# Ordering of the GpSimd constant setup in the first stage, and its wait for the stage-3 constant loads

A Trainium2 kernel in raw Bass, reviewed for correctness before it was run.

## The reference

~~~python
import numpy as np
import jax
import jax.numpy as jnp
def _softmax(x, axis=-1):
    return jax.nn.softmax(x, axis=axis)
def _gelu(x):
    return jax.nn.gelu(x, approximate=True)
def _silu(x):
    return jax.nn.silu(x)
def _sigmoid(x):
    return jax.nn.sigmoid(x)
def _layernorm(x, axis=-1, eps=1e-05):
    m = jnp.mean(x, axis=axis, keepdims=True)
    v = jnp.var(x, axis=axis, keepdims=True)
    return (x - m) / jnp.sqrt(v + eps)
def _scatter_add(tgt, idx, src, axis=0):
    return tgt.at[idx].add(src)
def _segment_sum(src, seg, n):
    return jax.ops.segment_sum(src, seg, n)
kernel_name = 'mk_audio_tower_d1_tok_audfeat512_r4_b992f4'
def setup_inputs(seed: int=0):
    np.random.seed(seed)
    _w = jnp.asarray
    def _rec_inputs():
        import jax
        import jax.numpy as jnp
        _rk = jax.random.key(seed)
        x = 7.22013e-05 + 1.00017 * jax.random.normal(jax.random.fold_in(_rk, 1), (16, 750, 128), jnp.float32)
        return x
    x = _rec_inputs()
    def _L0_tok_setup():
        import jax, jax.numpy as jnp
        import numpy as np
        H = 8
        TOP_FRAC = 0.2
        EPS = 1e-05
        def _layernorm(x, g, b):
            mu = jnp.mean(x, axis=-1, keepdims=True)
            var = jnp.mean((x - mu) ** 2, axis=-1, keepdims=True)
            return (x - mu) * jax.lax.rsqrt(var + EPS) * g + b
        key = jax.random.key(seed)
        ks = jax.random.split(key, 8)
        B, L, D, F = (8, 512, 128, 512)
        s = 0.02
        return {'x': jax.random.normal(ks[0], (B, L, D), jnp.float32), 'q_w': jax.random.normal(ks[1], (D, D), jnp.float32) * s, 'q_b': jnp.zeros((D,), jnp.float32), 'k_w': jax.random.normal(ks[2], (D, D), jnp.float32) * s, 'k_b': jnp.zeros((D,), jnp.float32), 'v_w': jax.random.normal(ks[3], (D, D), jnp.float32) * s, 'v_b': jnp.zeros((D,), jnp.float32), 'o_w': jax.random.normal(ks[4], (D, D), jnp.float32) * s, 'o_b': jnp.zeros((D,), jnp.float32), 'ln1_g': jnp.ones((D,), jnp.float32), 'ln1_b': jnp.zeros((D,), jnp.float32), 'f1_w': jax.random.normal(ks[5], (D, F), jnp.float32) * s, 'f1_b': jnp.zeros((F,), jnp.float32), 'f2_w': jax.random.normal(ks[6], (F, D), jnp.float32) * s, 'f2_b': jnp.zeros((D,), jnp.float32), 'ln2_g': jnp.ones((D,), jnp.float32), 'ln2_b': jnp.zeros((D,), jnp.float32), 'conv_w': jax.random.normal(ks[7], (D, D, 3), jnp.float32) * s, 'conv_b': jnp.zeros((D,), jnp.float32)}
    _L0_tok_all = _L0_tok_setup()
    _L0_tok_in = {k: v for k, v in _L0_tok_all.items() if k in ('q_w', 'q_b', 'k_w', 'k_b', 'v_w', 'v_b', 'o_w', 'o_b', 'ln1_g', 'ln1_b', 'f1_w', 'f1_b', 'f2_w', 'f2_b', 'ln2_g', 'ln2_b', 'conv_w', 'conv_b')}
    del _L0_tok_all
    def _L0_attn_setup():
        import jax, jax.numpy as jnp
        import numpy as np
        B, S, D = (8, 512, 128)
        key = jax.random.key(seed)
        k1, k2 = jax.random.split(key)
        lstm_out = jax.random.normal(k1, (B, S, D), dtype=jnp.float32)
        limit = float(np.sqrt(6.0 / (D + D)))
        attention_weights = jax.random.uniform(k2, (D, D), dtype=jnp.float32, minval=-limit, maxval=limit)
        return {'lstm_out': lstm_out, 'attention_weights': attention_weights}
    _L0_attn_all = _L0_attn_setup()
    _L0_attn_in = {k: v for k, v in _L0_attn_all.items() if k in ('attention_weights',)}
    del _L0_attn_all
    def _L0_ffn_setup():
        import jax, jax.numpy as jnp
        import numpy as np
        B, S, D = (8, 1024, 128)
        H = 512
        O = 128
        E = 8
        TOP_K = 1
        key = jax.random.key(seed)
        ks = jax.random.split(key, 8)
        sc = 0.02
        return {'x': jax.random.normal(ks[0], (B, S, D), dtype=jnp.float32), 'Wr': jax.random.normal(ks[1], (D, E), dtype=jnp.float32) * sc, 'br': jnp.zeros((E,), dtype=jnp.float32), 'W1': jax.random.normal(ks[2], (E, D, H), dtype=jnp.float32) * sc, 'b1': jnp.zeros((E, H), dtype=jnp.float32), 'W2': jax.random.normal(ks[3], (E, H, O), dtype=jnp.float32) * sc, 'b2': jnp.zeros((E, O), dtype=jnp.float32)}
    _L0_ffn_all = _L0_ffn_setup()
    _L0_ffn_in = {k: v for k, v in _L0_ffn_all.items() if k in ('Wr', 'br', 'W1', 'b1', 'W2', 'b2')}
    del _L0_ffn_all
    return {'x': x, 'L0_tok_q_w': _L0_tok_in['q_w'], 'L0_tok_q_b': _L0_tok_in['q_b'], 'L0_tok_k_w': _L0_tok_in['k_w'], 'L0_tok_k_b': _L0_tok_in['k_b'], 'L0_tok_v_w': _L0_tok_in['v_w'], 'L0_tok_v_b': _L0_tok_in['v_b'], 'L0_tok_o_w': _L0_tok_in['o_w'], 'L0_tok_o_b': _L0_tok_in['o_b'], 'L0_tok_ln1_g': _L0_tok_in['ln1_g'], 'L0_tok_ln1_b': _L0_tok_in['ln1_b'], 'L0_tok_f1_w': _L0_tok_in['f1_w'], 'L0_tok_f1_b': _L0_tok_in['f1_b'], 'L0_tok_f2_w': _L0_tok_in['f2_w'], 'L0_tok_f2_b': _L0_tok_in['f2_b'], 'L0_tok_ln2_g': _L0_tok_in['ln2_g'], 'L0_tok_ln2_b': _L0_tok_in['ln2_b'], 'L0_tok_conv_w': _L0_tok_in['conv_w'], 'L0_tok_conv_b': _L0_tok_in['conv_b'], 'L0_attn_attention_weights': _L0_attn_in['attention_weights'], 'L0_ffn_Wr': _L0_ffn_in['Wr'], 'L0_ffn_br': _L0_ffn_in['br'], 'L0_ffn_W1': _L0_ffn_in['W1'], 'L0_ffn_b1': _L0_ffn_in['b1'], 'L0_ffn_W2': _L0_ffn_in['W2'], 'L0_ffn_b2': _L0_ffn_in['b2']}
def reference(x, L0_tok_q_w, L0_tok_q_b, L0_tok_k_w, L0_tok_k_b, L0_tok_v_w, L0_tok_v_b, L0_tok_o_w, L0_tok_o_b, L0_tok_ln1_g, L0_tok_ln1_b, L0_tok_f1_w, L0_tok_f1_b, L0_tok_f2_w, L0_tok_f2_b, L0_tok_ln2_g, L0_tok_ln2_b, L0_tok_conv_w, L0_tok_conv_b, L0_attn_attention_weights, L0_ffn_Wr, L0_ffn_br, L0_ffn_W1, L0_ffn_b1, L0_ffn_W2, L0_ffn_b2):
    import jax
    import jax.numpy as jnp
    def _L0_tok_ref(x, q_w, q_b, k_w, k_b, v_w, v_b, o_w, o_b, ln1_g, ln1_b, f1_w, f1_b, f2_w, f2_b, ln2_g, ln2_b, conv_w, conv_b):
        import jax, jax.numpy as jnp
        import numpy as np
        H = 8
        TOP_FRAC = 0.2
        EPS = 1e-05
        def _layernorm(x, g, b):
            mu = jnp.mean(x, axis=-1, keepdims=True)
            var = jnp.mean((x - mu) ** 2, axis=-1, keepdims=True)
            return (x - mu) * jax.lax.rsqrt(var + EPS) * g + b
        B, L, D = x.shape
        hd = D // H
        scale = hd ** (-0.5)
        k_top = max(1, int(L * TOP_FRAC))
        def split_heads(t):
            return t.reshape(B, L, H, hd).transpose(0, 2, 1, 3)
        q = split_heads(x @ q_w + q_b)
        k = split_heads(x @ k_w + k_b)
        v = split_heads(x @ v_w + v_b)
        q_norm = jnp.sum(q * q, axis=-1)
        _, top_idx = jax.lax.top_k(q_norm, k_top)
        bi = jnp.arange(B)[:, None, None]
        hi = jnp.arange(H)[None, :, None]
        mask = jnp.zeros((B, H, L), bool).at[bi, hi, top_idx].set(True)
        q = q * mask[..., None]
        scores = jnp.einsum('bhld,bhmd->bhlm', q, k) * scale
        probs = jax.nn.softmax(scores, axis=-1)
        attn = jnp.einsum('bhlm,bhmd->bhld', probs, v)
        attn = attn.transpose(0, 2, 1, 3).reshape(B, L, D)
        attn_out = attn @ o_w + o_b
        h1 = _layernorm(x + attn_out, ln1_g, ln1_b)
        ff = jax.nn.relu(h1 @ f1_w + f1_b) @ f2_w + f2_b
        h2 = _layernorm(h1 + ff, ln2_g, ln2_b)
        fused = h2 + attn_out
        y = fused.transpose(0, 2, 1)
        y = jax.lax.conv_general_dilated(y, conv_w, window_strides=(1,), padding=[(1, 1)], dimension_numbers=('NCH', 'OIH', 'NCH')) + conv_b[None, :, None]
        y = jax.nn.relu(y)
        y = y.reshape(B, D, L // 2, 2).max(axis=-1)
        return y.transpose(0, 2, 1)
    def _L0_attn_ref(lstm_out, attention_weights):
        import jax, jax.numpy as jnp
        import numpy as np
        B, S, D = (8, 512, 128)
        proj = jnp.einsum('bsd,de->bse', lstm_out, attention_weights)
        scores = jnp.tanh(jnp.einsum('bsd,btd->bst', proj, lstm_out))
        attn = jax.nn.softmax(scores, axis=-1)
        return jnp.einsum('bst,btd->bsd', attn, lstm_out)
    def _L0_ffn_ref(x, Wr, br, W1, b1, W2, b2):
        import jax, jax.numpy as jnp
        import numpy as np
        B, S, D = (8, 1024, 128)
        H = 512
        O = 128
        E = 8
        TOP_K = 1
        b, s, d = x.shape
        xf = x.reshape(-1, d)
        router_logits = xf @ Wr + br
        topk_logits, topk_idx = jax.lax.top_k(router_logits, TOP_K)
        topk_gates = jax.nn.softmax(topk_logits, axis=1)
        out = jnp.zeros((xf.shape[0], O), dtype=x.dtype)
        for k in range(TOP_K):
            idx_k = topk_idx[:, k]
            gate_k = topk_gates[:, k:k + 1]
            for e in range(E):
                h = jax.nn.relu(xf @ W1[e] + b1[e])
                oe = h @ W2[e] + b2[e]
                mask = (idx_k == e)[:, None]
                out = out + jnp.where(mask, gate_k * oe, 0.0)
        return out.reshape(b, s, O)
    h = _L0_tok_ref(x, L0_tok_q_w, L0_tok_q_b, L0_tok_k_w, L0_tok_k_b, L0_tok_v_w, L0_tok_v_b, L0_tok_o_w, L0_tok_o_b, L0_tok_ln1_g, L0_tok_ln1_b, L0_tok_f1_w, L0_tok_f1_b, L0_tok_f2_w, L0_tok_f2_b, L0_tok_ln2_g, L0_tok_ln2_b, L0_tok_conv_w, L0_tok_conv_b)
    h = h + _L0_attn_ref(_layernorm(h, axis=-1), L0_attn_attention_weights)
    h = h + _L0_ffn_ref(_layernorm(h, axis=-1), L0_ffn_Wr, L0_ffn_br, L0_ffn_W1, L0_ffn_b1, L0_ffn_W2, L0_ffn_b2)
    return h
_drawn_inputs = setup_inputs
def setup_inputs(seed=0):
    import zlib
    import numpy as np
    out = dict(_drawn_inputs(seed))
    spreads = {'L0_tok_q_b': (0.0, 0.8),
     'L0_tok_k_b': (0.0, 0.8),
     'L0_tok_v_b': (0.0, 0.1),
     'L0_tok_o_b': (0.0, 0.1),
     'L0_tok_ln1_g': (1.0, 0.2),
     'L0_tok_ln1_b': (0.0, 0.1),
     'L0_tok_f1_b': (0.0, 0.1),
     'L0_tok_f2_b': (0.0, 0.1),
     'L0_tok_ln2_g': (1.0, 0.2),
     'L0_tok_ln2_b': (0.0, 0.1),
     'L0_tok_conv_b': (0.0, 0.1),
     'L0_ffn_br': (0.0, 0.1),
     'L0_ffn_b1': (0.0, 0.1),
     'L0_ffn_b2': (0.0, 0.1)}
    factors = {'L0_tok_q_w': 8.0, 'L0_tok_k_w': 8.0, 'L0_tok_v_w': 6.892}
    for name, (base, spread) in spreads.items():
        noise = np.random.default_rng([zlib.crc32(name.encode()), seed]).standard_normal(out[name].shape)
        drawn = base * np.exp(spread * noise) if base else spread * noise
        out[name] = jnp.asarray(drawn.astype(out[name].dtype))
    for name, factor in factors.items():
        out[name] = (out[name] * factor).astype(out[name].dtype)
    return out
~~~

## The kernel before

This version failed with a data race:

~~~text
RaceCondition: Serialization hazard (Pool instruction with Q7 core 6 writing SBUF partitions 96-111 then Pool instruction with Q7 core 0 writing SBUF partitions 96-111): the earlier instruction is Pool instruction #7 and engine Pool is only synchronized with Pool instructions through #4 when the current instruction issues; two Q7 cores both reading, or both writing, the same 16 SBUF partitions at the same time can corrupt data and hang the Pool engine (seen on trn2 hardware). Make the Pool engine wait for the earlier instruction's completion before it issues the current one.
Earlier instruction:
I-135 :  PL Memset out=[dt.float32@v_pad_set:[[1536, 125], [1, 1536]]] mode=Const constant=0  update:S[const_set]++1
Current instruction:
I-136 :  PL Memset out=[dt.bfloat16@kT_set+576000:[[6000, 3], [1, 6000]]] mode=Const constant=49024  update:S[const_set]++1
~~~

Parts that the change does not touch are left out, as marked.

~~~python
from contextlib import ExitStack
import concourse.bass as bass
from concourse import mybir
import numpy as np
F32 = mybir.dt.float32
BF16 = mybir.dt.bfloat16
I32 = mybir.dt.int32
ALU = mybir.AluOpType
ACT = mybir.ActivationFunctionType
AX = mybir.AxisListType
NB, L, D = 16, 750, 128
H = 8
HD = D // H
SCALE = float(HD) ** -0.5
K_TOP = max(1, int(L * 0.2))
EPS = 1e-5
FF = 512
TT = 125
NT = L // TT
HALF = L // 2
NG = NB * H
JT = 76
NJ = 2 * JT
PARTS = 6
KR = PARTS * HD
S = L // 2
ST = S // TT
NTILE = NB * ST
E = 8
EH = 512
BLK = 128
ROUNDER = 1.5 * 2.0 ** 23
CUTS = 4
NBLK = (NB * S) // BLK + E
assert NT * TT == L and ST * TT == S and K_TOP + 2 == NJ and NG == 128
COLS = ["o_b", "ln1_g", "ln1_b", "f2_b", "ln2_g", "ln2_b", "conv_b", "f1_b0", "f1_b1", "f1_b2", "f1_b3"]
# ... lines 37 to 54 left out
def stage3_tensors(sb):
    return {
# ... lines 57 to 61 left out
        "cw": sb("conv_taps", [D, 3, D]),
        "cols": sb("feature_cols", [D, len(COLS)]),
        "center": sb("center", [D, D]),
        "mean": sb("mean", [D, D]),
        "ident_bf": sb("ident_bf", [128, 128], BF16),
        "iota": sb("iota_f", [TT, NJ]),
        "iota_bf": sb("iota_bf", [TT, NJ], BF16),
        "slot_id": sb("slot_id", [JT, 2]),
        "eps": sb("eps", [D, 1]),
        "v_pad": sb("v_pad", [TT, NT, H, 32]),
        "kT": sb("kT", [KR + 3, H, L], BF16),
        "att": sb("att", [JT, 512]),
        "attp": sb("attp", [JT, 3, 512], BF16),
        "fu": sb("fu", [D, L + 2]),
    }
def stage3_loads(c, io):
    rows = {n: io[n].rearrange("(a n) -> a n", a=1).to_broadcast([TT, D]) for n in ("L0_tok_k_b", "L0_tok_v_b")}
    return [(c["wkv"][:, 0:D], io["L0_tok_k_w"]), (c["wkv"][:, D:2 * D], io["L0_tok_v_w"]),
            (c["kvb"][:, 0:D], rows["L0_tok_k_b"]), (c["kvb"][:, D:2 * D], rows["L0_tok_v_b"]),
            (c["wo"][:, :], io["L0_tok_o_w"]), (c["f1"][:, :], io["L0_tok_f1_w"]),
            (c["f2"][:, :, :], io["L0_tok_f2_w"].rearrange("(c p) d -> p c d", p=128)),
            (c["cw"][:, :, :], io["conv_w"]), (c["cols"][:, :], io["cols"]), (c["center"][:, :], io["c_center"]),
            (c["iota"][:, :], io["c_iota"].to_broadcast([TT, NJ])), (c["slot_id"][:, :], io["c_slot_id"])]
def norms_and_ranks(nc, t, io):
    BUFS = 4
    with ExitStack() as ctx:
        def sb(name, shape, dt=F32):
            return ctx.enter_context(nc.sbuf_tensor(name, shape, dt))
        def sem(name):
            return ctx.enter_context(nc.semaphore(name))
        wq = sb("wq", [D, D])
        qb = sb("qb_rows", [TT, D])
        x_in = [sb(f"x_in1{p}", [TT, NT, D]) for p in range(BUFS)]
        xT = [sb(f"xT1{p}", [D, L]) for p in range(2)]
        q_sb = [sb(f"q_sb{p}", [TT, NT * D]) for p in range(BUFS)]
        sq = [sb(f"sq{p}", [TT, NT * D]) for p in range(2)]
        qn_tok = sb("qn_tok", [TT, NT, NG])
        qn = sb("qn", [NG, L])
        top8 = sb("top8", [NG, 8])
        ones = sb("ones_row", [NG, L])
        count = sb("count", [NG, L])
        rank = sb("rank", [NG, L])
        rank_bf = sb("rank_bf", [NG, L], BF16)
        xT_ps = [ctx.enter_context(nc.psum_tensor(f"xT_ps{p}", [D, 2, 512], F32)) for p in range(2)]
        q_ps = [ctx.enter_context(nc.psum_tensor(f"q_ps{p}", [D, 2, 512], F32)) for p in range(2)]
        w_loaded = sem("w_loaded")
        const_loaded = sem("const_loaded")
        const_here = sem("const_here")
        const_set = sem("const_set")
        x_loaded = [sem(f"x_loaded1{p}") for p in range(BUFS)]
        xT_done = sem("xT_done1")
        xT_ready = sem("xT_ready1")
        q_done = sem("q_done")
        q_ready = sem("q_ready")
        q_stored = [sem(f"q_stored{p}") for p in range(BUFS)]
        sq_ready = sem("sq_ready")
        norm_ready = sem("norm_ready")
        norms_turned = sem("norms_turned")
        top = sem("top_step")
        ranks_ready = sem("ranks_ready")
        ranks_turned = sem("ranks_turned")
        ranks_out = sem("ranks_out")
        x_v = io["x"].rearrange("b (n p) d -> b p n d", p=TT)
        with nc.Block() as block:
            @block.sync
            def _(sp):
                sp.dma_start(t["ident"][:, :], io["c_ident"]).then_inc(w_loaded, 16)
                sp.dma_start(wq[:, :], io["L0_tok_q_w"]).then_inc(w_loaded, 16)
                sp.dma_start(qb[:, :], io["L0_tok_q_b"].rearrange("(a n) -> a n", a=1).to_broadcast([TT, D])).then_inc(w_loaded, 16)
                def load(b, p, j):
                    wait_before(sp, xT_done, b - BUFS + 1)
                    sp.dma_start(x_in[p][:, :, :], x_v[bass.ds(b, 1), :, :, :].rearrange("b p n d -> (b p) n d")).then_inc(x_loaded[p], 16)
                rounds(sp, [(3, load)], NB, BUFS, 2)
                loads = stage3_loads(t["stage3"], io)
                for dst, src in loads:
                    sp.dma_start(dst, src).then_inc(const_loaded, 16)
                sp.wait_ge(const_loaded, 16 * len(loads))
                sp.sem_inc(const_here, 1)
                sp.wait_ge(ranks_ready, 1)
                sp.dma_start(io["rank_rows"], rank_bf[:, :]).then_inc(ranks_out, 16)
                sp.wait_ge(ranks_out, 16)
            @block.gpsimd
            def _(pool):
                c = t["stage3"]
                pool.memset(c["mean"][:, :], 1.0 / D).then_inc(const_set, 1)
                pool.memset(c["eps"][:, :], EPS).then_inc(const_set, 1)
                pool.memset(c["v_pad"][:, :, :, :], 0.0).then_inc(const_set, 1)
                pool.memset(c["kT"][KR:KR + 3, :, :], -1.0).then_inc(const_set, 1)
                pool.memset(c["fu"][:, :], 0.0).then_inc(const_set, 1)
                for k in range(3):
                    pool.memset(c["attp"][:, k, :], 0.0).then_inc(const_set, 1)
                pool.memset(c["att"][:, :], 0.0).then_inc(const_set, 1)
                pool.wait_ge(const_set, 9)
                for odd in range(2):
                    pool.memset(c["v_pad"][:, :, odd:H:2, HD * (1 - odd):HD * (1 - odd) + 1], 1.0).then_inc(const_set, 1)
                pool.wait_ge(const_here, 1)
                pool.tensor_copy(c["iota_bf"][:, :], c["iota"][:, :]).then_inc(const_set, 1)
                pool.wait_ge(w_loaded, 48)
                pool.tensor_copy(c["ident_bf"][:, :], t["ident"][:, :]).then_inc(const_set, 1)
                pool.wait_ge(const_set, 13)
            @block.tensor
            def _(pe):
                pe.wait_ge(w_loaded, 48)
                def turn_x(b, p, j):
                    pe.wait_ge(x_loaded[p], 16 * j + 16)
                    for n in range(NT):
                        mm = pe.transpose(xT_ps[p % 2][:, n // 3, (n % 3) * TT:(n % 3 + 1) * TT],
                                          x_in[p][:, n, :], t["ident"][0:TT, 0:TT])
                    mm.then_inc(xT_done, 1)
                def project(b, p, j):
                    pe.wait_ge(xT_ready, b + 1)
                    wait_before(pe, q_ready, b - 1)
                    for n in range(NT):
                        mm = pe.matmul(q_ps[p % 2][0:TT, n // 3, (n % 3) * D:(n % 3 + 1) * D],
                                       xT[p % 2][:, n * TT:(n + 1) * TT], wq[:, :], start=True, stop=True)
                    mm.then_inc(q_done, 1)
                rounds(pe, [(1, turn_x), (0, project)], NB, BUFS, 2)
                pe.wait_ge(norm_ready, NB)
                for n in range(NT):
                    mm = pe.transpose(xT_ps[0][:, n // 3, (n % 3) * TT:(n % 3 + 1) * TT], qn_tok[:, n, :],
                                      t["ident"][0:TT, 0:TT])
                mm.then_inc(norms_turned, 1)
                pe.wait_ge(ranks_ready, 1)
                for n in range(NT):
                    mm = pe.transpose(q_ps[0][0:TT, n // 3, (n % 3) * NG:(n % 3 + 1) * NG], rank[:, n * TT:(n + 1) * TT],
                                      t["ident"][:, :])
                mm.then_inc(ranks_turned, 1)
            @block.scalar
            def _(act):
                act.preload_act_table_set("natural_log_exp_and_others")
                for p in range(BUFS):
                    act.sem_inc(q_stored[p], 16)
                def take_xT(b, p, j):
                    act.wait_ge(xT_done, b + 1)
                    act.activation(xT[p % 2][:, :].rearrange("p (a c) -> p a c", a=2), xT_ps[p % 2][:, :, 0:HALF],
                                   ACT.Copy).then_inc(xT_ready, 1)
                def square(b, p, j):
                    act.wait_ge(q_ready, b + 1)
                    wait_before(act, norm_ready, b - 1)
                    act.activation(sq[p % 2][:, :], q_sb[p][:, :], ACT.Square).then_inc(sq_ready, 1)
                    act.dma_start(io["q_rows"][bass.ds(b, 1), :, :].rearrange("b p n -> (b p) n"), q_sb[p][:, :]).then_inc(q_stored[p], 16)
                rounds(act, [(1, take_xT), (0, square)], NB, BUFS, 2)
                for p in range(BUFS):
                    act.wait_ge(q_stored[p], 16 * (NB // BUFS) + 16)
            @block.vector
            def _(dve):
                step = [0]
                def chain(ins):
                    step[0] += 1
                    ins.then_inc(top, 1)
                    dve.wait_ge(top, step[0])
                chain(dve.memset(ones[:, :], 1.0))
# ... lines 214 to 244 left out
def sequences(nc, t, io):
    P_TILES = ["xT", "k", "v"]
    A_ONLY = [f"kt{i}" for i in range(4)] + ["g0", "g1"] + [f"max{i}" for i in range(2 * H)] + ["mt"] + [f"s{h}" for h in range(H)]
    E_TILES = ["c2", "m2", "cv", "ht"]
    D_ONLY = ["sc", "o", "c1", "m1", "f0", "f1", "f2", "f3", "ff"]
    A_TILES = [step for part, step in order() if step in P_TILES + A_ONLY]
    D_TILES = [step for part, step in order() if step in E_TILES + D_ONLY]
    A_SLOTS = 2
    FIRST_A, FIRST_D = A_TILES.index("xT"), D_TILES.index("sc")
    EMPTY = [("P", name) for name in A_TILES[FIRST_A:] if name not in P_TILES] + [("ADE", "xT"), ("ADE", "k")] \
# ... lines 255 to 257 left out
    A_PER = len(A_TILES) // A_SLOTS
    D_PER = len(D_TILES)
    assert A_PER * A_SLOTS == len(A_TILES)
    c = t["stage3"]
    wkv, kvb, wo, f1, f2, cw, cols, center, mean, ident_bf, iota_bf, slot_id, eps = [
        c[n] for n in ("wkv", "kvb", "wo", "f1", "f2", "cw", "cols", "center", "mean", "ident_bf", "iota_bf", "slot_id", "eps")]
    with ExitStack() as ctx:
        def sb(name, shape, dt=F32):
            return ctx.enter_context(nc.sbuf_tensor(name, shape, dt))
        def sem(name):
            return ctx.enter_context(nc.semaphore(name))
        x_in = sb("x_in", [TT, NT, D])
        q_in = sb("q_in", [TT, NT * H, HD])
        xT = [sb(f"xT{p}", [D, L]) for p in range(2)]
        kf = sb("kf", [TT, NT * H, HD])
        q_rest = sb("q_rest", [TT, NT * H, HD])
        k_rest = sb("k_rest", [TT, NT * H, HD])
        qst = sb("qst", [TT, NT * H, PARTS, HD], BF16)
        kst = sb("kst", [TT, NT * H, PARTS, HD], BF16)
        v_pad = c["v_pad"]
        rank_cur = sb("rank_cur", [TT, NT, H])
        rank_bc = sb("rank_bc", [JT, H * L], BF16)
        G = sb("G", [TT, NT, H, NJ], BF16)
        GT = sb("GT", [JT, 2, H * L], BF16)
        kT = c["kT"]
        qT = sb("qT", [KR + 3, H * NJ], BF16)
        mx = sb("mx", [JT, 2 * H])
        mx_rest = sb("mx_rest", [JT, 2 * H])
# ... lines 286 to 290 left out
        rden = sb("rden", [JT, 4, 4])
        att, attp = c["att"], c["attp"]
        att_rest = sb("att_rest", [JT, 512])
        attT = sb("attT", [D, L])
# ... lines 295 to 300 left out
        rl = sb("rl", [128, FF // 128, L])
        fu = c["fu"]
        hp = sb("hp", [D, S])
        hT = sb("hT", [D, S])
        h_sb = sb("h_sb", [TT, ST * D])
        a_ps = [ctx.enter_context(nc.psum_tensor(f"a_ps{s}", [128, 2, 512], F32)) for s in range(A_SLOTS)]
        d_ps = ctx.enter_context(nc.psum_tensor("d_ps", [128, 2, 512], F32))
        pv_ps = ctx.enter_context(nc.psum_tensor("pv_ps", [128, 512], F32))
        at_ps = ctx.enter_context(nc.psum_tensor("at_ps", [128, 512], F32))
# ... lines 310 to 347 left out
        def credit(slot):
            return len([n for n in A_TILES[:FIRST_A] if a_slot(n) == slot])
        def a_tile(name):
            return a_ps[a_slot(name)]
# ... lines 352 to 357 left out
        def gate(eng):
            eng.sem_inc(gates[eng], 1)
        def two(ap):
            return ap.rearrange("p (a c) -> p a c", a=2)
        def two_of_three(ap, n):
            return ap[0:TT, :, 0:3 * n].rearrange("p a (t c) -> p a t c", t=3)
        KTS = TT + 1
        def turned_k(i):
            return a_tile(f"kt{i}")[0:KR, :, 0:NT * KTS // 2].bitcast(BF16).rearrange("p g (n c) -> p g n c", n=NT)[:, :, :, 0:TT]
        x_v = io["x"].rearrange("b (n p) d -> b p n d", p=TT)
        def run(eng, part_p, part_a, part_d, part_e, hand_on=None):
            SHARE = {"P": (part_p, 1), "A": (part_a, 0), "D": (part_d, -1), "E": (part_e, -2)}
# ... lines 370 to 386 left out
        ORDER = order()
        with nc.Block() as block:
            @block.sync
            def _(sp):
                sp.sem_inc(h_stored, 16)
                def load(b, pb):
                    await_a(sp, a_done, "xT", b - 1)
# ... lines 394 to 404 left out
                def max_rows(b, pb):
                    sp.wait_ge(mxT_ready, b + 1)
                    gate(sp)
                    for k in range(3):
                        sp.dma_start(qT[KR + k:KR + k + 1, :], mxT[2 * H * k:2 * H * (k + 1), :]).then_inc(mx_rows, 16)
                def store_h(b, pb):
                    sp.wait_ge(h_ready, b + 1)
# ... lines 412 to 416 left out
            def _(pool):
# ... lines 418 to 422 left out
                def copy_q(b, pb):
                    pool.wait_ge(rounded["q"], 2 * b + 2)
                    gate(pool)
                    for src, to in Q_COPIES:
                        ins = pool.tensor_copy(qst[:, :, to, :], qst[:, :, src, :])
                    ins.then_inc(copied["q"], 1)
                def residual_bias(b, pb):
                    pool.wait_ge(d_free, d_count("o", b))
# ... lines 431 to 439 left out
            def _(pe):
                for slot in range(A_SLOTS):
                    pe.sem_inc(a_done[slot], credit(slot))
                pe.sem_inc(d_done, FIRST_D)
                def taken(b, names, fill=None):
                    for slot in range(A_SLOTS):
# ... lines 446 to 458 left out
                def turn_x(b, pb):
                    pe.wait_ge(x_loaded, 16 * b + 16)
                    ps = fill_a("xT", b)
                    for n in range(NT):
                        mm = pe.transpose(ps[:, n // 3, (n % 3) * TT:(n % 3 + 1) * TT], x_in[:, n, :], t["ident"][0:TT, 0:TT])
                    filled_a(mm, "xT")
                def project(name, w):
# ... lines 466 to 472 left out
                def turn_k(i):
                    def go(b, pb):
# ... lines 475 to 477 left out
                        for g in range(2):
                            for n in range(NT):
                                mm = pe.transpose(ps[0:KR, g, :].bitcast(BF16)[:, n * KTS:n * KTS + TT],
                                                  kst[:, n * H + 2 * i + g, :, :].rearrange("p a d -> p (a d)"),
                                                  ident_bf[0:TT, 0:TT])
                        filled_a(mm, f"kt{i}")
                    return go
                def gather(i):
                    def go(b, pb):
# ... lines 487 to 490 left out
                        for g in range(4):
                            h = 4 * i + g
                            for n in range(NT):
                                mm = pe.matmul(ps[0:KR, g // 2, (g % 2) * NJ:(g % 2 + 1) * NJ],
                                               qst[:, n * H + h, :, :].rearrange("p a d -> p (a d)"), G[:, n, h, :],
                                               start=(n == 0), stop=(n == NT - 1))
                        filled_a(mm, f"g{i}")
                    return go
                def scores_for_max(i):
                    h, jt = i // 2, i % 2
                    def go(b, pb):
                        ps = fill_a(f"max{i}", b, [f"kt{h // 2}", f"g{h // 4}"])
                        for c in range(2):
                            mm = pe.matmul(ps[0:JT, c, 0:HALF], qT[0:KR, i * JT:(i + 1) * JT],
                                           kT[0:KR, h, c * HALF:(c + 1) * HALF], start=True, stop=True)
                        filled_a(mm, f"max{i}")
                    return go
                def turn_max(b, pb):
# ... lines 509 to 511 left out
                    filled_a(pe.transpose(ps[0:6 * H, 0, 0:JT // 2].bitcast(BF16), mxp[:, :, :].rearrange("p a s -> p (a s)"),
                                          ident_bf[0:JT, 0:JT]), "mt")
                def scores(h):
                    def go(b, pb):
                        pe.wait_ge(mx_rows, 48 * b + 48)
                        ps = fill_a(f"s{h}", b)
                        for n in range(NT):
                            mm = pe.matmul(ps[0:TT, n // 3, (n % 3) * NJ:(n % 3 + 1) * NJ], kT[:, h, n * TT:(n + 1) * TT],
                                           qT[:, h * NJ:(h + 1) * NJ], start=True, stop=True)
                        filled_a(mm, f"s{h}")
                    return go
                def values(q):
                    def go(b, pb):
                        taken(b, ["v"] + [f"s{4 * q + g}" for g in range(4)])
                        wait_before(pe, au_ready, b)
                        for n in range(NT):
                            for g in range(4):
                                mm = pe.matmul(pv_ps[32 * g:32 * g + 32, q * NJ:(q + 1) * NJ], v_pad[:, n, 4 * q + g, :],
                                               Pt[:, 4 * q + g, n * NJ:(n + 1) * NJ], start=(n == 0), stop=(n == NT - 1))
                        mm.then_inc(pv_done[q], 1)
                    return go
                def turn_att(b, pb):
                    pe.wait_ge(au_ready, b + 1)
                    for q in range(2):
                        for jt in range(2):
                            mm = pe.transpose(at_ps[0:JT, (2 * q + jt) * 128:(2 * q + jt + 1) * 128],
                                              au[:, q, jt * JT:(jt + 1) * JT], t["ident"][:, :])
                    mm.then_inc(at_done, 1)
                def scatter(step):
                    c, odd = step // 2, step % 2
                    def go(b, pb):
                        if step == 0:
# ... lines 544 to 546 left out
                        for k in range(3):
                            for jt in range(2):
                                for g in range(4):
                                    h = 2 * g + odd
                                    at = (2 * (h // 4) + jt) * 128 + 32 * (h % 4)
                                    mm = pe.matmul(d_ps[32 * g:32 * g + 32, c, 0:HALF], attp[:, k, at:at + 32],
                                                   GT[:, jt, h * L + c * HALF:h * L + (c + 1) * HALF],
                                                   start=(odd == 0 and k == 0 and jt == 0), stop=(odd == 1 and k == 2 and jt == 1))
                        if step == 3:
                            mm.then_inc(d_done, 1)
                    return go
                def dense(name, terms, waits):
                    def go(b, pb):
# ... lines 560 to 562 left out
                        for c in range(2):
                            for k, (w, data) in enumerate(terms):
                                mm = pe.matmul(ps[:, c, 0:HALF], w, data[:, c * HALF:(c + 1) * HALF],
                                               start=(k == 0), stop=(k == len(terms) - 1))
                        mm.then_inc(d_done, 1)
                    return go
                def convolve(c):
                    def go(b, pb):
# ... lines 571 to 574 left out
                        for tap in range(3):
                            mm = pe.matmul(d_ps[:, c, 0:n], cw[:, tap, :], fu[:, at + tap:at + tap + n],
                                           start=(tap == 0), stop=(tap == 2))
                        if c == 1:
                            mm.then_inc(d_done, 1)
                    return go
                def turn_h(b, pb):
                    pe.wait_ge(hT_ready, b + 1)
                    ps = fill_d("ht", b)
                    for n in range(ST):
                        mm = pe.transpose(ps[0:TT, 0, n * D:(n + 1) * D], hT[:, n * TT:(n + 1) * TT], t["ident"][:, :])
                    mm.then_inc(d_done, 1)
                part_p = {"xT": turn_x, "k": project("k", wkv[:, 0:D]), "v": project("v", wkv[:, D:2 * D])}
# ... lines 588 to 602 left out
                part_d["c1"] = dense("c1", [(center[:, :], r[:, :])], [lambda b: pe.wait_ge(r_ready, 2 * b + 1)])
                part_d["m1"] = dense("m1", [(mean[:, :], sq[:, :])], [lambda b: pe.wait_ge(sq_ready, 2 * b + 1)])
                for i in range(4):
                    part_d[f"f{i}"] = dense(f"f{i}", [(f1[:, i * 128:(i + 1) * 128], h1[:, :])],
# ... lines 607 to 609 left out
                part_e["c2"] = dense("c2", [(center[:, :], r[:, :])], [lambda b: pe.wait_ge(r_ready, 2 * b + 2)])
                part_e["m2"] = dense("m2", [(mean[:, :], sq[:, :])], [lambda b: pe.wait_ge(sq_ready, 2 * b + 2)])
                def hand_on(name, b):
                    if name in A_TILES:
                        fill_a(name, b)
                        pe.sem_inc(a_done[a_slot(name)], 1)
                    else:
                        fill_d(name, b)
                        pe.sem_inc(d_done, 1)
                run(pe, part_p, part_a, part_d, part_e, hand_on)
            @block.scalar
            def _(act):
                act.preload_act_table_set("natural_log_exp_and_others")
                for slot in range(A_SLOTS):
                    act.sem_inc(a_free[slot], credit(slot))
                act.sem_inc(d_free, FIRST_D)
                def take_xT(b, pb):
                    await_a(act, a_done, "xT", b)
                    wait_before(act, r_ready, 2 * b - 3)
                    act.activation(two(xT[pb][:, :]), a_tile("xT")[:, :, 0:HALF], ACT.Copy).then_inc(a_free[a_slot("xT")], 1)
                def take_kT(i):
                    def go(b, pb):
                        await_a(act, a_done, f"kt{i}", b)
                        act.activation(kT[0:KR, 2 * i:2 * i + 2, :].rearrange("p g (n c) -> p g n c", n=NT), turned_k(i), ACT.Copy)\
                           .then_inc(a_free[a_slot(f"kt{i}")], 1)
                    return go
                def take_qT(i):
                    def go(b, pb):
                        await_a(act, a_done, f"g{i}", b)
                        act.activation(qT[0:KR, i * 4 * NJ:(i + 1) * 4 * NJ].rearrange("p (a c) -> p a c", a=2),
                                       a_tile(f"g{i}")[0:KR, :, 0:2 * NJ], ACT.Copy).then_inc(a_free[a_slot(f"g{i}")], 1)
                    return go
                def exps(h):
# ... lines 643 to 668 left out
                def take_c(i):
                    def go(b, pb):
# ... lines 671 to 673 left out
                        act.wait_ge(sq_ready, 2 * b + i)
                        act.sem_inc(d_free, 1)
                    return go
                def take_m(i):
                    def go(b, pb):
                        act.wait_ge(d_done, d_count(f"m{i}", b))
                        act.activation(two(sq[:, :]), d_ps[:, :, 0:HALF], ACT.Ln, bias=eps[:, :]).then_inc(d_free, 1)
                        act.wait_ge(d_free, d_count(f"m{i}", b))
                        act.activation(sq[:, :], sq[:, :], ACT.Exp, scale=-0.5).then_inc(rstd_ready, 1)
# ... lines 683 to 691 left out
                def take_h(b, pb):
# ... lines 693 to 695 left out
                    act.wait_ge(h_ready, b + 1)
                    act.sem_inc(d_free, 1)
                part_p = {"xT": take_xT,
                          "q_first": round_part("q", 1, qst[:, :, 0, :], q_in[:, :, :], "g1"),
# ... lines 700 to 711 left out
                def hand_on(name, b):
                    if name in D_TILES:
                        act.wait_ge(d_done, d_count(name, b))
                        act.sem_inc(d_free, 1)
                    elif name != "k":
                        await_a(act, a_done, name, b)
                        act.sem_inc(a_free[a_slot(name)], 1)
                run(act, part_p, part_a, part_d, part_e, hand_on)
            @block.vector
            def _(dve):
                def one_hots(part):
                    def go(b, pb):
# ... lines 724 to 727 left out
                        for h in range(H):
                            ins = dve.tensor_scalar(G[:, part, h, :], iota_bf[:, :], rank_cur[:, part, h:h + 1], None, ALU.is_equal)
                        if part == NT - 1:
                            ins.then_inc(g_ready, 1)
                    return go
                def slot_rows(b, pb):
                    dve.wait_ge(rank_loaded, 16 * b + 16)
                    wait_before(dve, d_done, d_count("sc", b - 1))
                    for jt in range(2):
                        ins = dve.tensor_scalar(GT[:, jt, :], rank_bc[:, :], slot_id[:, jt:jt + 1], None, ALU.is_equal)
                    ins.then_inc(gt_ready, 1)
                def take_k(b, pb):
                    await_a(dve, a_done, "k", b)
# ... lines 741 to 744 left out
                def take_v(b, pb):
                    await_a(dve, a_done, "v", b)
                    wait_before(dve, pv_done[1], b)
                    for a in range(2):
                        for odd in range(2):
                            ins = dve.tensor_tensor(
                                v_pad[:, 3 * a:3 * a + 3, odd:H:2, HD * odd:HD * odd + HD],
                                a_tile("v")[0:TT, a, 0:3 * D].rearrange("p (n h d) -> p n h d", n=3, h=H)[:, :, odd:H:2, :],
                                kvb[:, D:2 * D].rearrange("p (h d) -> p h d", h=H)[:, odd:H:2, :].unsqueeze(1)
                                .to_broadcast([TT, 3, H // 2, HD]), ALU.add)
                    ins.then_inc(a_free[a_slot("v")], 1)
                def take_kT(i):
                    def go(b, pb):
                        await_a(dve, a_done, f"kt{i}", b)
                        dve.tensor_copy(kT[0:KR, 2 * i:2 * i + 2, :].rearrange("p g (n c) -> p g n c", n=NT), turned_k(i))\
                           .then_inc(a_free[a_slot(f"kt{i}")], 1)
                    return go
# ... lines 762 to 777 left out
                def take_max_rows(b, pb):
                    await_a(dve, a_done, "mt", b)
                    dve.tensor_copy(mxT[:, :], a_tile("mt")[0:6 * H, 0, 0:JT // 2].bitcast(BF16)).then_inc(mxT_ready, 1)
                    dve.wait_ge(mxT_ready, b + 1)
                    dve.sem_inc(a_free[a_slot("mt")], 1)
                def take_att(b, pb):
                    dve.wait_ge(at_done, b + 1)
                    at = at_ps[0:JT, :].rearrange("p (s g d) -> p s g d", s=4, g=4)
                    to = att[:, :].rearrange("p (s g d) -> p s g d", s=4, g=4)
                    for odd in range(2):
                        dve.reciprocal(rden[:, :, odd:4:2], at[:, :, odd:4:2, HD * (1 - odd)]).then_inc(att_step, 1)
                    dve.wait_ge(att_step, 7 * b + 2)
                    for odd in range(2):
# ... lines 791 to 794 left out
                    dve.wait_ge(att_step, 7 * b + 4)
                    dve.tensor_copy(attp[:, 0, :], att[:, :]).then_inc(att_step, 1)
                    dve.wait_ge(att_step, 7 * b + 5)
                    dve.tensor_tensor(att_rest[:, :], att[:, :], attp[:, 0, :], ALU.subtract).then_inc(att_step, 1)
                    dve.wait_ge(att_step, 7 * b + 6)
                    dve.tensor_copy(attp[:, 1, :], att_rest[:, :]).then_inc(att_step, 1)
                    dve.wait_ge(att_step, 7 * b + 7)
                    dve.tensor_tensor(attp[:, 2, :], att_rest[:, :], attp[:, 1, :], ALU.subtract).then_inc(attp_ready, 1)
                def copy_k(b, pb):
                    dve.wait_ge(rounded["k"], 2 * b + 2)
                    for src, to in K_COPIES:
                        ins = dve.tensor_copy(kst[:, :, to, :], kst[:, :, src, :])
                    ins.then_inc(copied["k"], 1)
                def residual1(b, pb):
                    dve.wait_ge(d_free, d_count("o", b))
# ... lines 810 to 863 left out
ACT_KT = ()
ACT_F = (0, 1, 2, 3)
K_COPIES = ((0, 3), (0, 5), (1, 4))
Q_COPIES = ((0, 1), (0, 2), (3, 4))
# ... lines 868 to 875 left out
def tanh_attention(nc, t, io):
    BUFS = 4
    with ExitStack() as ctx:
        def sb(name, shape, dt=F32):
            return ctx.enter_context(nc.sbuf_tensor(name, shape, dt))
        def sem(name):
            return ctx.enter_context(nc.semaphore(name))
# ... lines 883 to 900 left out
        zT_ps = ctx.enter_context(nc.psum_tensor("zT_ps", [128, 512], F32))
        pT_ps = ctx.enter_context(nc.psum_tensor("pT_ps", [128, 512], F32))
        s_ps = ctx.enter_context(nc.psum_tensor("s_ps", [128, ST, 512], F32))
        o_ps = ctx.enter_context(nc.psum_tensor("o_ps4", [128, 512], F32))
        uT_ps = ctx.enter_context(nc.psum_tensor("uT_ps", [128, 512], F32))
        l_ps = ctx.enter_context(nc.psum_tensor("l_ps", [128, 512], F32))
# ... lines 907 to 923 left out
        with nc.Block() as block:
# ... lines 925 to 1020 left out
            def _(dve):
# ... lines 1022 to 1026 left out
                def variance(k, src, b):
# ... lines 1028 to 1033 left out
                    dve.wait_ge(mv_ready[k], ST * b + ST)
                    dve.tensor_scalar(ve[k][:, :], mv[k][:, :, 1], EPS, None, ALU.add).then_inc(ve_ready[k], 1)
                def normalize(k, src, dst, b):
                    dve.wait_ge(rs_ready[k], b + 1)
                    for n in range(ST):
                        ins = dve.tensor_scalar(dst(n), src(n), mv[k][:, n, 0:1], rs[k][:, n:n + 1], ALU.subtract, ALU.mult)
                    ins.then_inc(n_ready[k], 1)
                def h_variance(b, p, j):
                    dve.wait_ge(h_loaded[p], 16 * j + 16)
# ... lines 1043 to 1066 left out
def route(nc, t, io):
    with ExitStack() as ctx:
        def sb(name, shape, dt=F32):
            return ctx.enter_context(nc.sbuf_tensor(name, shape, dt))
        def sem(name):
            return ctx.enter_context(nc.semaphore(name))
# ... lines 1073 to 1098 left out
        i_ps = ctx.enter_context(nc.psum_tensor("i_ps", [128, 512], F32))
        p_ps = ctx.enter_context(nc.psum_tensor("p_ps", [128, 512], F32))
        t_ps = ctx.enter_context(nc.psum_tensor("t_ps", [128, 512], F32))
# ... lines 1102 to 1109 left out
        with nc.Block() as block:
# ... lines 1111 to 1135 left out
            def _(dve):
                n_step = [0]
                def chain(ins):
                    n_step[0] += 1
                    ins.then_inc(step5, 1)
                    dve.wait_ge(step5, n_step[0])
                def tiles(ap):
# ... lines 1143 to 1202 left out
def experts(nc, t, io):
    NC = EH // 128
    BODY = 6
    UB, OB = BODY, 3
    AHEAD = 4
    assert NBLK % BODY == 0
    with ExitStack() as ctx:
        def sb(name, shape, dt=F32):
            return ctx.enter_context(nc.sbuf_tensor(name, shape, dt))
        def sem(name):
            return ctx.enter_context(nc.semaphore(name))
# ... lines 1214 to 1221 left out
        uT_ps = [ctx.enter_context(nc.psum_tensor(f"uTb_ps{p}", [128, 512], F32)) for p in range(2)]
        h_ps = [ctx.enter_context(nc.psum_tensor(f"h_ps{p}", [128, 512], F32)) for p in range(2)]
        hT_ps = [ctx.enter_context(nc.psum_tensor(f"hT_ps{p}", [128, 512], F32)) for p in range(2)]
        o_ps = [ctx.enter_context(nc.psum_tensor(f"ob_ps{p}", [128, 512], F32)) for p in range(2)]
# ... lines 1226 to 1249 left out
        with nc.Block() as block:
# ... lines 1251 to 1267 left out
            def _(pe):
                pe.wait_ge(t["experts_loaded"], 16 * 4 * E)
                held = []
                def turn_u(j, k, m):
                    pe.wait_ge(gathered[k], 16 * m + 16)
                    pe.transpose(uT_ps[k % 2][:, 0:BLK], rows[k][:, 0:D], t["ident"][:, :]).then_inc(u_turned, 1)
                def up(j, k, m):
                    e = first_use(pe, held, j, m)
# ... lines 1276 to 1320 left out
def audio_tower(nc, io):
    with ExitStack() as ctx:
        def sb(name, shape, dt=F32):
            return ctx.enter_context(nc.sbuf_tensor(name, shape, dt))
        t = {"ident": sb("ident", [128, 128])}
        with nc.sbuf_tensor("rank_tok", [TT, NT, NG], F32) as rank_tok:
            t["rank_tok"] = rank_tok
            with ExitStack() as inner:
                t["stage3"] = stage3_tensors(lambda name, shape, dt=F32: inner.enter_context(nc.sbuf_tensor(name, shape, dt)))
                norms_and_ranks(nc, t, io)
                sequences(nc, t, io)
        t["z_set"] = ctx.enter_context(nc.semaphore("z_set"))
        t["experts_loaded"] = ctx.enter_context(nc.semaphore("experts_loaded"))
# ... lines 1334 to 1360 left out
def kernel(**inputs):
# ... lines 1362 to 1370 left out
    for name, a in laid.items():
        arrays[f"in_{name}"] = a
        io[name] = nc.dram_tensor(f"in_{name}", a.shape, mybir.dt.from_np(a.dtype), kind="ExternalInput").ap()
    io["out"] = nc.dram_tensor("out_0", (NB, S, D), F32, kind="ExternalOutput").ap()
    for name, shape, dt in (("q_rows", (NB, TT, NT * D), F32), ("rank_rows", (NG, L), BF16), ("h_rows", (NB, TT, ST * D), F32),
                            ("token_rows", (1 + NB * S, 2 * D), F32)):
        io[name] = nc.dram_tensor(name, shape, dt, kind="Internal").ap()
# ... lines 1378 to 1381 left out
~~~

## The change

The Pool engine prepares the constants of the third stage while the first stage runs: `mean`, `eps`, the zeroed tiles, the one-columns of `v_pad`, the -1 rows of `kT`, and two bf16 copies. The previous version let these Pool instructions overlap, and one that starts at partition 96 collided with one that starts at partition 0. Each Pool instruction now signals `const_set` and waits for its own signal before the next one issues. The relay semaphore `const_here` is dropped, and Pool waits on the load semaphore `const_loaded` itself.

~~~diff
--- before.py
+++ after.py
@@ -105,9 +105,8 @@
         xT_ps = [ctx.enter_context(nc.psum_tensor(f"xT_ps{p}", [D, 2, 512], F32)) for p in range(2)]
         q_ps = [ctx.enter_context(nc.psum_tensor(f"q_ps{p}", [D, 2, 512], F32)) for p in range(2)]
         w_loaded = sem("w_loaded")
         const_loaded = sem("const_loaded")
-        const_here = sem("const_here")
         const_set = sem("const_set")
         x_loaded = [sem(f"x_loaded1{p}") for p in range(BUFS)]
         xT_done = sem("xT_done1")
         xT_ready = sem("xT_ready1")
@@ -135,31 +134,33 @@
                 loads = stage3_loads(t["stage3"], io)
                 for dst, src in loads:
                     sp.dma_start(dst, src).then_inc(const_loaded, 16)
                 sp.wait_ge(const_loaded, 16 * len(loads))
-                sp.sem_inc(const_here, 1)
                 sp.wait_ge(ranks_ready, 1)
                 sp.dma_start(io["rank_rows"], rank_bf[:, :]).then_inc(ranks_out, 16)
                 sp.wait_ge(ranks_out, 16)
             @block.gpsimd
             def _(pool):
                 c = t["stage3"]
-                pool.memset(c["mean"][:, :], 1.0 / D).then_inc(const_set, 1)
-                pool.memset(c["eps"][:, :], EPS).then_inc(const_set, 1)
-                pool.memset(c["v_pad"][:, :, :, :], 0.0).then_inc(const_set, 1)
-                pool.memset(c["kT"][KR:KR + 3, :, :], -1.0).then_inc(const_set, 1)
-                pool.memset(c["fu"][:, :], 0.0).then_inc(const_set, 1)
+                done = [0]
+                def chain(ins):
+                    done[0] += 1
+                    ins.then_inc(const_set, 1)
+                    pool.wait_ge(const_set, done[0])
+                chain(pool.memset(c["mean"][:, :], 1.0 / D))
+                chain(pool.memset(c["eps"][:, :], EPS))
+                chain(pool.memset(c["v_pad"][:, :, :, :], 0.0))
+                for odd in range(2):
+                    chain(pool.memset(c["v_pad"][:, :, odd:H:2, HD * (1 - odd):HD * (1 - odd) + 1], 1.0))
+                chain(pool.memset(c["kT"][KR:KR + 3, :, :], -1.0))
+                chain(pool.memset(c["fu"][:, :], 0.0))
                 for k in range(3):
-                    pool.memset(c["attp"][:, k, :], 0.0).then_inc(const_set, 1)
-                pool.memset(c["att"][:, :], 0.0).then_inc(const_set, 1)
-                pool.wait_ge(const_set, 9)
-                for odd in range(2):
-                    pool.memset(c["v_pad"][:, :, odd:H:2, HD * (1 - odd):HD * (1 - odd) + 1], 1.0).then_inc(const_set, 1)
-                pool.wait_ge(const_here, 1)
-                pool.tensor_copy(c["iota_bf"][:, :], c["iota"][:, :]).then_inc(const_set, 1)
+                    chain(pool.memset(c["attp"][:, k, :], 0.0))
+                chain(pool.memset(c["att"][:, :], 0.0))
+                pool.wait_ge(const_loaded, 16 * len(stage3_loads(c, io)))
+                chain(pool.tensor_copy(c["iota_bf"][:, :], c["iota"][:, :]))
                 pool.wait_ge(w_loaded, 48)
-                pool.tensor_copy(c["ident_bf"][:, :], t["ident"][:, :]).then_inc(const_set, 1)
-                pool.wait_ge(const_set, 13)
+                chain(pool.tensor_copy(c["ident_bf"][:, :], t["ident"][:, :]))
             @block.tensor
             def _(pe):
                 pe.wait_ge(w_loaded, 48)
                 def turn_x(b, p, j):
~~~

## The check

The check is the build for the chip, then a run in the instruction-level simulator with its race detector on. The run must end, and the outputs must be finite and agree with the reference within bounds. The ways it can end:

A. it passes
B. a data race: two accesses to the same memory (SBUF, PSUM or DRAM) that nothing orders, a PSUM bank conflict among them
C. a semaphore race: a wait that different increments can meet, or an increment or clear that is not ordered with a wait and can change what the wait sees
D. deadlock or hang: instructions wait on each other for ever, whether the build finds the cycle, the simulator stops, or the run times out
E. NaN or inf turns up in an output or on the way
F. wrong values: finite, but they differ from the reference by more than the check allows
G. a read of memory that was never written or still holds another tile's data, or an access out of bounds
H. the build refuses the kernel: no space, an operand or instruction that the hardware rules do not allow, or a check of the builder such as low-precision accumulation
I. the chip stops the program with an error

## The review, before the run

**The reported hazard.** `kT[KR:KR + 3]` starts at partition 96. The tool message shows Q7 core 0 serving that start, while core 6 serves partitions 96-111 of a tile that starts at 0. The Trainium skill's GPSIMD Engine Reference says consecutive Pool instructions are no barrier between cores.

Every Pool instruction of this block now goes through `chain`, which does `ins.then_inc(const_set, 1)` and then `pool.wait_ge(const_set, done[0])`. The `kT` memset therefore issues after the `v_pad` memsets have completed. `fu`, which starts at partition 0, issues after `kT` has completed. Both sides of the collision are closed.

**Counts on `const_set`.**
- The increments are `mean` 1, `eps` 2, `v_pad` 3, the two one-columns 4 and 5, `kT` 6, `fu` 7, `attp` 8 to 10, `att` 11, `iota_bf` 12 and `ident_bf` 13.
- Each wait equals the number of increments issued so far. Only Pool increments the semaphore, so no other increment can meet a wait early.
- The last `chain` waits for 13, so nothing is in flight when the block ends.

**Counts on `const_loaded`.**
- `stage3_loads` returns twelve pairs: two `wkv`, two `kvb`, `wo`, `f1`, `f2`, `cw`, `cols`, `center`, `iota` and `slot_id`.
- SP adds 16 for each, 192 in all, and Pool waits for `16 * len(...)` = 192. Only the complete total meets that wait, so sharing one semaphore among in-flight DMAs is harmless.
- The second call of `stage3_loads` only builds access patterns and issues no DMA.
- SP waits on the same value. Two waiters on a semaphore that only rises do not disturb each other, and `w_loaded` is already shared by PE and Pool.

**Deadlock.** SP issues these loads after its x rounds, which wait on `xT_done` from PE. No visible PE or ACT wait in this block depends on Pool. Pool waiting for 192 closes no cycle. `w_loaded` reaches 48 from three DMAs.

**Removed name.** `const_here` had one visible producer and one visible waiter, and both are gone. A use in the omitted DVE lines would be a build error, but ranking has no reason to use it.

**Values.**
- The whole-tile zero of `v_pad` completes before the one-columns are set: column 16 for even heads, column 0 for odd heads.
- `take_v` writes columns `HD * odd` onward, so the ones survive every trip.
- The zeros in `att` remain in the columns the scatter needs empty, and the zero edges of `fu` remain for the convolution.
- `iota_bf` holds integers up to 151, exact in bf16. The -1 in `kT` is exact.
- `iota` is read after 192 and `ident` after 48, so neither copy reads unwritten memory.

**Stage-1 buffers, rechecked.**
- `xT_ps[p % 2]` is refilled by `turn_x(b+2)` after `project(b)` waited for `xT_ready` at `b + 1`.
- `xT[p % 2]` is rewritten after `square(b)` waited for `q_ready`, which follows the matmuls that read it.
- `q_ps` is guarded by `wait_before(pe, q_ready, b - 1)`, and `sq` by `norm_ready`.
- The two PSUM pairs take 8 banks, unchanged. SBUF is unchanged, and there is one semaphore fewer.

**Later Pool work.** In `copy_q` the three copies run without waits between them, but all operands start at partition 0, so each core keeps its own partitions. The copies read parts 0 and 3 and write 1, 2 and 4, so none reads what another writes.

**Least trust.** The earlier run stopped at Pool instruction #8, so the move of the constants into stage 1 has not been exercised downstream. The omitted Pool lines of `sequences` and of the later stages could hold another start partition other than 0. The visible `pv_ps` bank also receives both `q` halves, and its reader's waits are omitted. Nothing visible is wrong there, and this change touches none of it.

Chances: A 0.79, B 0.08, C 0.02, D 0.02, E 0.01, F 0.03, G 0.02, H 0.02, I 0.01.

Forecast: A

## The result

The version passed the check.

## Why

The earlier run shows what had to change. Its message pairs the memset of `v_pad` (`out=[dt.float32@v_pad_set:[[1536, 125], [1, 1536]]]`), where core 6 writes partitions 96-111, with the memset of `kT` on three partitions, where core 0 writes the same group. `KR` is 6 × 16 = 96, so an operand that starts at 96 is served by core 0, while one that starts at 0 has core 6 there. The message says Pool was synchronized only through instruction #4, because none of those memsets had a wait in between.

**Before `kT`.** The zero fill of `v_pad` and its two one-column fills each cover partitions 96-111. Each goes through `chain`, whose `pool.wait_ge(const_set, done[0])` holds Pool until that instruction has completed. `kT` issues after count 5.

**After `kT`.** `fu` starts at 0 and reaches partition 96 through core 6. `chain(pool.memset(c["kT"][KR:KR + 3, :, :], -1.0))` waits for count 6 first. Leaving that one instruction out of `chain` would put `kT` and `fu` in the same conflict from the other side. `attp` and `att` stop at partition 75, but `iota_bf` and `ident_bf` also reach the group. All come after the wait on `kT`.

**The count.** `done` and `const_set` rise together, from 1 to 13, and in the lines shown no other engine raises the semaphore. A `then_inc(const_set, 1)` outside `chain` would leave `done` one behind, so a later wait could be met before its own instruction completed.

**The constant loads.** Twelve DMAs add 16 each, and Pool waits for `16 * len(stage3_loads(c, io))` = 192. The Trainium skill's page DMA: Bandwidth & Descriptors says an intermediate value does not tell which bytes have landed, and that DMAs in flight on one semaphore can fill each other's counts. A wait for 176 could therefore pass before `iota` had arrived. The full total has no such freedom. The second call of `stage3_loads` builds a list and starts no DMA.

**Values.** The ones in `v_pad` are written after the zero fill. In the reverse order the zero fill would erase them, and `take_att` would take the reciprocal of zero denominators. `take_v` writes only the other 16 columns, and `take_kT` writes only `kT[0:KR]`, so the ones and the -1 rows outlast every trip.

**Not settled.** The earlier run stopped before Pool reached `pool.wait_ge(const_here, 1)`, so it says nothing for or against that relay. By the start partitions above, one completion wait on each side of `kT` would keep it apart from the other instructions on this group. A version with only those two waits was not run. The remaining waits inside `chain` were not shown to be needed. The lines left out are vouched for only by the passing run.

## On a chip

No chip run is shown. The overlap rule itself comes from the chip by the tool message ("seen on trn2 hardware"), and the code now has a completion wait after each Pool instruction of this setup. How far the outputs on a chip stand from the reference remains open.

## The review in hindsight

The forecast was right. The deciding step was to test the conflict in both directions: `kT` issues after the `v_pad` memsets, and `fu`, "which starts at partition 0, issues after `kT` has completed". Counting `const_set` to 13 and `const_loaded` to 192 then closed the two ways in which the new waits could have passed early.

One phrase can mislead. What it calls "the move of the constants into stage 1" is not part of this change: both versions set them in the same Pool block of `norms_and_ranks`, and the diff only orders them and drops the relay. The real point was that the earlier run ended before any later stage ran. The sentence on deadlock names PE and ACT but not SP, whose visible waits (`xT_done`, `const_loaded`, `ranks_ready`, `ranks_out`) name no semaphore that the Pool lines shown raise; the producer of `ranks_ready` is among the lines left out. Neither point affects the result.

## What to carry to other kernels

For consecutive Pool instructions, compare start partitions as well as tensors: two unrelated tiles can put two Q7 cores on the same 16 partitions when one starts at 96 and the other at 0. Check the odd instruction against all those before it and after it that reach its partitions, not just its neighbours, and look for a completion wait on both sides. Where several DMAs share a semaphore, no value below the full total of the increments issued on it shows that all of them have landed.
